# A change to a kernel

A Trainium2 kernel in raw Bass. Each change is traced through the code before it is run; then its result is given, and at the end why.

## The inputs

From the reference program:

~~~python
kernel_name = 'mk_gnn_preln_d1_gnn_r8_4f04fe'
~~~

The reference program's inputs, by name, type and shape:

~~~text
x: float32 [12500, 64]
src: int32 [400000]
dst: int32 [400000]
edge_attr_64: float32 [400000, 64]
L0_gnn_Wo1: float32 [128, 128]
L0_gnn_bo1: float32 [128]
L0_gnn_Wo2: float32 [128, 64]
L0_gnn_bo2: float32 [64]
L0_gnn_Wi1: float32 [128, 128]
L0_gnn_bi1: float32 [128]
L0_gnn_Wi2: float32 [128, 64]
L0_gnn_bi2: float32 [64]
L0_gnn_Wn1: float32 [128, 128]
L0_gnn_bn1: float32 [128]
L0_gnn_Wn2: float32 [128, 64]
L0_gnn_bn2: float32 [64]
~~~

## The kernel

This version passes the check below. Parts that the changes do not touch are left out, as marked.

~~~python
from contextlib import ExitStack
import concourse.bass as bass
from concourse import mybir
P = 128
F32 = mybir.dt.float32
BF16 = mybir.dt.bfloat16
I32 = mybir.dt.int32
U32 = mybir.dt.uint32
U16 = mybir.dt.uint16
ALU = mybir.AluOpType
ACT = mybir.ActivationFunctionType
AX_X = mybir.AxisListType.X
FEAT = 64
HID = 128
TILES = 4
GROUP = TILES * P
WINDOW = 64
EPS = 1e-5
C_SLOT = slice(0, TILES)
C_REL = slice(TILES, 2 * TILES)
C_MASKS = slice(2 * TILES, 4 * TILES)
C_IN = slice(2 * TILES, 4 * TILES, 2)
C_OUT = slice(2 * TILES + 1, 4 * TILES, 2)
C_KEY = slice(4 * TILES, 5 * TILES)
FIELDS = 5 * TILES
class Shapes:
    def __init__(self, n_nodes, n_edges):
        self.nodes, self.edges = n_nodes, n_edges
        self.per_part = -(-n_nodes // P)
        self.padded = self.per_part * P
        self.slots = 2 * self.padded
        self.groups = -(-n_edges // GROUP)
        self.last_e0 = n_edges - GROUP
        self.repeated = GROUP * self.groups - n_edges
        self.blocks = -(-self.groups // P)
        assert self.repeated % TILES == 0 and (self.repeated // TILES) % 32 == 0
        assert self.groups >= 16 and n_edges >= GROUP and WINDOW <= self.padded
def gnn_kernel(nc, x, src, dst, ea, Wo1, bo1, Wo2, bo2, Wi1, bi1, Wi2, bi2, Wn1, bn1, Wn2, bn2, out):
    sh = Shapes(x.shape[0], src.shape[0])
    proj = nc.dram_tensor("proj", (sh.padded, 2 * HID), F32, kind="Internal").ap()
    row_keys = nc.dram_tensor("row_keys", (sh.blocks * P, 2 * GROUP), U16, kind="Internal").ap()
    bases = nc.dram_tensor("bases", (sh.blocks, P), I32, kind="Internal").ap()
    tables = [nc.dram_tensor(f"flow{t}", (sh.slots + P, FEAT), F32, kind="Internal").ap() for t in range(TILES)]
    with ExitStack() as ctx:
        def sb(name, shape, dt=F32):
            return ctx.enter_context(nc.sbuf_tensor(name, shape, dt))
        keep = {
            "zeros": sb("zeros", [P, 2 * sh.per_part * FEAT // (2 * STEP)]),
            "cols": sb("cols", [P, sh.groups, FIELDS]),
            "ident": sb("ident", [P, P]),
            "tri": sb("tri", [P, P]),
            "pid": sb("pid", [P, 1]),
            "spare": sb("spare", [P, 1]),
            "w_edge": sb("w_edge", [P, HID]),
            "w_second": sb("w_second", [P, 2 * FEAT]),
            "w_n1": sb("w_n1", [P, HID]),
            "w_n2": sb("w_n2", [P, FEAT]),
            "b_n1": sb("b_n1", [P, 1]),
            "ones3": sb("ones3", [3, P], BF16),
            "bias3": sb("bias3", [3, B_END], BF16),
            "base_row": sb("base_row", [1, sh.blocks * P], I32),
            "flag": sb("flag", [1, 1], I32),
        }
        tables_zeroed = ctx.enter_context(nc.semaphore("tables_zeroed"))
        x_again = ctx.enter_context(nc.semaphore("x_again"))
        prepare(nc, sh, keep, x, src, dst, Wo1, bo1, Wo2, bo2, Wi1, bi1, Wi2, bi2, Wn1, bn1, Wn2, bn2,
                proj, row_keys, bases, tables, tables_zeroed)
        x_sb = sb("x_kept", [P, sh.per_part, FEAT])
# ... lines 69 to 76 stand in the diff
    for turn in range(first):
        body(turn)
    with eng.Fori(first, turns - 1) as turn:
        body(turn)
    body(turns - 1)
def load_nodes(eng, sh, x, x_sb, loaded):
    J, full = sh.per_part, P - 1
    tail = sh.nodes - full * J
    for a, b in ((0, 112), (112, full)):
        eng.dma_start(x_sb[a:b, :, :], x[a * J:b * J, :].rearrange("(p j) f -> p j f", j=J)).then_inc(loaded, 16)
    for at, rows in ((0, x[full * J:sh.nodes, :]), (tail, x[0:J - tail, :])):
        eng.dma_start(x_sb[full:P, at:at + rows.shape[0], :],
                      rows.rearrange("(p j) f -> p j f", p=1)).then_inc(loaded, 16)
def prepare(nc, sh, keep, x, src, dst, Wo1, bo1, Wo2, bo2, Wi1, bi1, Wi2, bi2, Wn1, bn1, Wn2, bn2,
            proj, row_keys, bases, tables, tables_zeroed):
    cols, ident, tri, pid, spare = (keep[k] for k in ("cols", "ident", "tri", "pid", "spare"))
    NB, J = sh.blocks, sh.per_part
    steps = J // STEP
    turns = steps // 2
    assert J % (2 * STEP) == 0
    whole = (sh.groups - 1) // P
    odd = sh.groups - 1 - whole * P
    zero_runs = 2 * STEP
    zero_len = sh.slots * FEAT // P // zero_runs
    halves = (slice(0, J // 2), slice(J // 2, J))
    FIRST = 4
    with ExitStack() as ctx:
        def sb(name, shape, dt=F32):
            return ctx.enter_context(nc.sbuf_tensor(name, shape, dt))
        def sem(name):
            return ctx.enter_context(nc.semaphore(name))
        src_i = sb("src_i", [P, NB, GROUP], I32)
        dst_i = sb("dst_i", [P, NB, GROUP], I32)
        slot_r = sb("slot_r", [P, NB, GROUP])
# ... lines 111 to 117 stand in the diff
        base_i = sb("base_i", [P, NB], I32)
# ... lines 119 to 125 stand in the diff
        eps = sb("eps", [P, 1])
        total = sb("total", [P, J])
        var = sb("var", [P, J])
        rstd = sb("rstd", [P, J])
# ... lines 130 to 140 stand in the diff
        dst_in = sem("dst_in")
        const_made = sem("const_made")
        zero_made = sem("zero_made")
        chain = sem("chain")
        biases_split = sem("biases_split")
        biases_in = sem("biases_in")
        cleared = sem("cleared")
        centred = sem("centred")
        squared = sem("squared")
        var_made = sem("var_made")
        rooted = sem("rooted")
        rstd_made = sem("rstd_made")
        normed_made = sem("normed_made")
        hT_tr = sem("hT_tr")
        hT_made = sem("hT_made")
        proj_done = sem("proj_done")
        proj_copied = sem("proj_copied")
# ... lines 158 to 174 stand in the diff
            for ids, ids_i, ids_in in ((src, src_i, src_in), (dst, dst_i, dst_in)):
                sp.dma_start(ids_i[:, 0:whole, :],
                             ids[0:whole * P * GROUP].rearrange("(b q e) -> q b e", q=P, e=GROUP)).then_inc(ids_in, 16)
# ... lines 178 to 199 stand in the diff
            pool.memset(ident[:], 0.0).then_inc(cleared, 1)
            pool.memset(tri[:], 1.0).then_inc(cleared, 1)
            pool.memset(keep["ones3"][:], 1.0).then_inc(const_made, 1)
            pool.memset(eps[:], EPS).then_inc(const_made, 1)
            pool.iota(pid[:], pattern=[[0, 1]], base=0, channel_multiplier=1,
                      allow_small_or_imprecise_dtypes=True).then_inc(const_made, 1)
            pool.iota(spare[:], pattern=[[0, 1]], base=sh.slots, channel_multiplier=1,
                      allow_small_or_imprecise_dtypes=True).then_inc(const_made, 1)
            pool.wait_ge(cleared, 2)
            pool.affine_select(out=ident[:], in_=ident[:], compare_op=ALU.not_equal, fill=1.0, base=0,
                               pattern=[[-1, P]], channel_multiplier=1).then_inc(const_made, 1)
            pool.affine_select(out=tri[:], in_=tri[:], compare_op=ALU.is_ge, fill=0.0, base=0,
                               pattern=[[1, P]], channel_multiplier=-1).then_inc(const_made, 1)
            pool.memset(zeros[:], 0.0).then_inc(zero_made, 1)
            pool.wait_ge(rstd_made, 1)
            def norm(turn):
                for r in range(2):
                    s = turn * 2 + r
                    nodes = bass.ds(s * STEP, STEP)
                    if not isinstance(turn, int) or turn > 0:
                        pool.wait_ge(hT_tr, s - 1)
                    pool.tensor_tensor(normed[:, r, :, :], x_sb[:, nodes, :],
                                       rstd[:, nodes].unsqueeze(2).to_broadcast([P, STEP, FEAT]),
                                       ALU.mult).then_inc(normed_made, 1)
# ... lines 224 to 242 stand in the diff
                    act.wait_ge(var_made, 1)
                act.activation(squares, x_sb[:, nodes, :], ACT.Square).then_inc(squared, 1)
            act.wait_ge(var_made, 2)
            act.wait_ge(const_made, N_CONST)
            act.activation(rstd[:], var[:], ACT.Sqrt, scale=1.0 / FEAT, bias=eps[:]).then_inc(rooted, 1)
            def relu_nodes(s, r):
# ... lines 249 to 255 stand in the diff
                    act.wait_ge(proj_done, 2 * s + part + 1)
                    if part == 0 and (not isinstance(s, int) or s >= 2):
                        act.wait_ge(proj_stored[r], turn * 16)
                    act.activation(proj_sb[:, r, tiles, :].rearrange("p t n -> p (t n)"),
                                   ps_proj[:, tiles.start * 2 * HID:tiles.stop * 2 * HID],
                                   ACT.Copy).then_inc(proj_copied, 1)
                act.wait_ge(proj_copied, 2 * s + 2)
                act.dma_start(proj.rearrange("(p j) n -> p (j n)", j=J)[:, bass.ds(s * (STEP * 2 * HID), STEP * 2 * HID)],
                              proj_sb[:, r, :, :].rearrange("p t n -> p (t n)")).then_inc(proj_stored[r], 16)
            def body(turn):
                for r in range(2):
                    s = turn * 2 + r
                    if not isinstance(s, int) or s + 1 < steps:
                        relu_nodes(s + 1, 1 - r)
# ... lines 270 to 277 stand in the diff
            def link(ins):
# ... lines 279 to 292 stand in the diff
                nc.vector.scalar_tensor_tensor(x_sb[:, nodes, :],
                                               total[:, nodes].unsqueeze(2).to_broadcast([P, J // 2, FEAT]),
                                               -1.0 / FEAT, x_sb[:, nodes, :], ALU.mult, ALU.add).then_inc(centred, 1)
            for h, nodes in enumerate(halves):
                dve.wait_ge(squared, h + 1)
                nc.vector.tensor_reduce(var[:, nodes], squares, AX_X, ALU.add).then_inc(var_made, 1)
            dve.wait_ge(src_in, 16 * 4)
            dve.wait_ge(dst_in, 16 * 4)
            nc.vector.tensor_tensor(out_r[:], src_i[:], dst_i[:], ALU.is_lt)
            link(nc.vector.tensor_tensor(in_r[:], src_i[:], dst_i[:], ALU.is_gt))
            dve.wait_ge(rooted, 1)
            nc.vector.reciprocal(rstd[:], rstd[:]).then_inc(rstd_made, 1)
            dve.wait_ge(var_made, 2)
            link(nc.vector.scalar_tensor_tensor(slot_r[:], src_i[:], 2.0, out_r[:], ALU.mult, ALU.add))
            link(nc.vector.scalar_tensor_tensor(key_r, dst_i[:], 2.0, out_r[:], ALU.mult, ALU.add))
            nc.vector.tensor_reduce(dmin[:], dst_i[:], AX_X, ALU.min)
            link(nc.vector.tensor_reduce(dmax[:], dst_i[:], AX_X, ALU.max))
            link(nc.vector.tensor_scalar(dmin[:], dmin[:], float(sh.padded - WINDOW), None, ALU.min))
            nc.vector.tensor_copy(base_i[:], dmin[:]).then_inc(base_made, 1)
            nc.vector.tensor_scalar(base2[:], dmin[:], 2.0, None, ALU.mult)
# ... lines 313 to 348 stand in the diff
                    pe.reg_mov(held, due)
                    pe.reg_mov(held, copied)
                pe.wait_ge(normed_made, 1)
                pe.wait_ge(normed_made, due)
                if not isinstance(s, int) or s >= 1:
                    pe.wait_ge(hT_made, copied)
                for t in range(STEP):
                    last = nc.tensor.transpose(ps_hT[0:FEAT, t * P:(t + 1) * P], normed[:, r, t, :], ident[:])
                last.then_inc(hT_tr, 1)
            def project(s, r):
                pe.wait_ge(hT_made, s + 1)
                for part, tiles in enumerate((range(0, FIRST), range(FIRST, STEP))):
                    if not isinstance(s, int) or s >= 1:
# ... lines 362 to 370 stand in the diff
                    s = turn * 2 + r
                    if not isinstance(s, int) or s + 1 < steps:
                        turn_over(s + 1, 1 - r)
                    project(s, r)
            turn_over(0, 0)
# ... lines 376 to 392 stand in the diff
        self.ring4, self.ring2 = s % 4, s % 2
        self.turn = it + s // 4
def run_steps(eng, groups, lag, step):
    turns = groups // 4
    for i in range(8):
        step(0, i)
    with eng.Fori(2, turns) as it:
        for s in range(4):
            step(it, s)
    for s in range(groups + lag - 4 * turns):
        step(turns, s)
def edge_phase(nc, sh, keep, ea, proj, row_keys, tables, tables_zeroed, x, x_sb, x_again):
    cols, ident, tri, pid, spare = (keep[k] for k in ("cols", "ident", "tri", "pid", "spare"))
    G = sh.groups
    LAG = 3
    with ExitStack() as ctx:
        def sb(name, shape, dt=F32):
            return ctx.enter_context(nc.sbuf_tensor(name, shape, dt))
        def ps(name, shape):
            return ctx.enter_context(nc.psum_tensor(name, shape, F32))
        def sem(name):
            return ctx.enter_context(nc.semaphore(name))
        edges_sb = sb("edges_sb", [P, 4, TILES, FEAT])
        keys_sb = sb("keys_sb", [P, 4, 2, GROUP], U16)
        window = sb("window", [P, 4, HID])
        col = sb("col", [P, 4, FIELDS])
        masked = sb("masked", [P, 2, TILES, 2, FEAT])
        onehot = sb("onehot", [P, 2, GROUP])
        same = sb("same", [P, 4, TILES, P])
        later = sb("later", [P, 4, TILES])
        kept = sb("kept", [P, 2, TILES])
        slot_u = sb("slot_u", [P, 4, TILES], U32)
        key_u = sb("key_u", [P, 2, TILES], U32)
        picked = sb("picked", [P, 2, TILES, HID])
        maskedT = sb("maskedT", [P, 2, GROUP])
        hidden = sb("hidden", [P, 2, GROUP])
        both = sb("both", [P, 2, TILES, 2, FEAT])
        message = sb("message", [P, 2, TILES, FEAT])
        flow_sb = sb("flow_sb", [P, 4, TILES, FEAT])
        ps_t = ps("ps_t", [P, 2, 512])
        ps_h = ps("ps_h", [P, 2, 512])
        ps_z = ps("ps_z", [P, 2, 512])
        ps_f = ps("ps_f", [P, 2, 512])
        edges_in = [sem(f"edges_in{r}") for r in range(4)]
        keys_in = [sem(f"keys_in{r}") for r in range(4)]
        window_in = [sem(f"window_in{r}") for r in range(4)]
        picked_in = [sem(f"picked_in{r}") for r in range(2)]
# ... lines 440 to 456 left out
        block = ctx.enter_context(nc.Block())
        def each_path(eng, program):
            with eng.register("wide_flag") as flag:
                eng.reg_load(flag, keep["flag"][0:1, 0:1])
# ... lines 461 to 465 left out
        def _(sp):
            def program(general):
                def load(it, s):
# ... lines 469 to 472 left out
                    e0 = min(i * GROUP, sh.last_e0) if static else i * GROUP
                    if not static or i >= 4:
                        sp.wait_ge(masked_made, i - 3)
                    sp.dma_start(edges_sb[:, r, :, :].rearrange("p t f -> p (t f)"),
                                 ea[bass.ds(e0, GROUP), :].rearrange("(p t) f -> p (t f)", t=TILES)
                                 ).then_inc(edges_in[r], 16)
                    if not static or i >= 4:
                        sp.wait_ge(same_made, i - 3)
                        if not general:
                            sp.wait_ge(onehot_made, i - 3)
                    sp.dma_start(keys_sb[:, r, :, :].rearrange("p k e -> p (k e)"),
                                 row_keys[bass.ds(i, 1), :].to_broadcast([P, 2 * GROUP])).then_inc(keys_in[r], 16)
                    if not general:
                        base = sp.value_load(keep["base_row"][0:1, bass.ds(i, 1)], min_val=0,
                                             max_val=sh.padded - WINDOW)
                        if not static or i >= 4:
                            sp.wait_ge(first_done, i - 3)
                        sp.dma_start(window[:, r, :],
                                     proj[bass.ds(base, WINDOW), :].rearrange("n (d h) -> (n d) h", d=2)
                                     ).then_inc(window_in[r], 16)
                run_steps(sp, G, 0, load)
            each_path(sp, program)
            load_nodes(sp, sh, x, x_sb, x_again)
        @block.vector
        def _(dve):
            def program(general):
                def step(it, s):
# ... lines 500 to 505 left out
                    if front:
                        if old:
                            dve.wait_ge(kept_made, i - 3)
                        nc.vector.tensor_copy(col[:, r, :],
                                              cols[:, bass.ds(i, 1), :].rearrange("p a k -> p (a k)")
                                              ).then_inc(col_made, 1)
                    if back:
# ... lines 513 to 515 left out
                        nc.vector.scalar_tensor_tensor(
                            both[:, d.ring2, :, :, :].rearrange("p t d f -> p (t d) f"),
                            ps_z[:, d.ring2, :].rearrange("p (m f) -> p m f", f=FEAT), 0.0,
                            col[:, d.ring4, C_MASKS].unsqueeze(2).to_broadcast([P, 2 * TILES, FEAT]),
                            ALU.max, ALU.mult).then_inc(both_made, 1)
                    if front:
# ... lines 522 to 525 left out
                        nc.vector.tensor_tensor(
                            masked[:, g.ring2, :, :, :],
                            edges_sb[:, r, :, :].unsqueeze(2).to_broadcast([P, TILES, 2, FEAT]),
                            col[:, r, C_MASKS].rearrange("p (t d) -> p t d", d=2).unsqueeze(3)
                            .to_broadcast([P, TILES, 2, FEAT]), ALU.mult).then_inc(masked_made, 1)
# ... lines 531 to 533 left out
                        for t in range(TILES):
                            last = nc.vector.scalar_tensor_tensor(
                                same[:, r, t, :], keys_sb[:, r, 0, t * P:(t + 1) * P], col[:, r, t:t + 1],
                                tri[:], ALU.is_equal, ALU.mult, accum_out=later[:, r, t:t + 1])
                        last.then_inc(same_made, 1)
                    if back:
# ... lines 540 to 547 left out
                        nc.vector.scalar_tensor_tensor(
                            kept[:, d.ring2, :], later[:, d.ring4, :], 1.0, col[:, d.ring4, C_REL],
                            ALU.is_equal, ALU.mult).then_inc(kept_made, 1)
                    if front:
                        if general:
# ... lines 553 to 555 left out
                            nc.vector.tensor_copy(key_u[:, g.ring2, :], col[:, r, C_KEY]).then_inc(key_made, 1)
# ... lines 557 to 561 left out
                    if back:
# ... lines 563 to 566 left out
                        nc.vector.tensor_scalar(slot_u[:, d.ring4, :], kept[:, d.ring2, :], spare[:, 0:1], None,
# ... lines 568 to 571 left out
        def _(pe):
            def program(general):
                def step(it, s):
# ... lines 575 to 578 left out
                    if on(a):
# ... lines 580 to 582 left out
                        for t in range(TILES):
                            last = nc.tensor.transpose(
                                ps_t[:, a.ring2, t * P:(t + 1) * P],
                                masked[:, a.ring2, t, :, :].rearrange("p d f -> p (d f)"), ident[:])
                        last.then_inc(transposed, 1)
                    if on(c):
# ... lines 589 to 591 left out
                        nc.tensor.matmul(
                            ps_z[:, c.ring2, :].rearrange("p (t n) -> p t n", t=TILES), keep["ones3"][:],
                            keep["bias3"][:, B_SECOND:B_SECOND + 2 * FEAT].unsqueeze(1).to_broadcast([3, TILES, 2 * FEAT]),
                            start=True, stop=False)
                        for t in range(TILES):
                            last = nc.tensor.matmul(
                                ps_z[:, c.ring2, t * P:(t + 1) * P], hidden[:, c.ring2, t * P:(t + 1) * P],
                                keep["w_second"][:], start=False, stop=(t == TILES - 1))
                        last.then_inc(second_done, 1)
                    if on(b):
# ... lines 602 to 604 left out
                        nc.tensor.matmul(ps_h[:, b.ring2, :], keep["w_edge"][:], maskedT[:, b.ring2, :],
                                         start=True, stop=False)
                        if general:
                            rounds = b.n // 2 if static else it * 2 + (s - 1) // 2
                            pe.wait_ge(picked_in[b.ring2], 16 * TILES * (rounds + 1))
                            for t in range(TILES):
                                last = nc.tensor.matmul(ps_h[:, b.ring2, t * P:(t + 1) * P],
                                                        picked[:, b.ring2, t, :], ident[:],
                                                        start=False, stop=(t == TILES - 1))
                        else:
                            pe.wait_ge(window_in[b.ring4], 16 * (b.turn + 1))
                            pe.wait_ge(onehot_made, b.n + 1)
                            last = nc.tensor.matmul(ps_h[:, b.ring2, :], window[:, b.ring4, :],
                                                    onehot[:, b.ring2, :], start=False, stop=True)
                        last.then_inc(first_done, 1)
                    if on(d):
# ... lines 621 to 624 left out
                        for t in range(TILES):
                            last = nc.tensor.matmul(ps_f[:, d.ring2, t * FEAT:(t + 1) * FEAT], same[:, d.ring4, t, :],
                                                    message[:, d.ring2, t, :], start=True, stop=True)
                        last.then_inc(summed, 1)
# ... lines 629 to 631 left out
        def _(act):
            def program(general):
                def step(it, s):
# ... lines 635 to 638 left out
                    if on(a):
# ... lines 640 to 642 left out
                        act.activation(maskedT[:, a.ring2, :], ps_t[:, a.ring2, :], ACT.Copy).then_inc(maskedT_made, 1)
# ... lines 644 to 646 left out
                            act.wait_ge(second_done, b.n - 1)
                        act.activation(hidden[:, b.ring2, :], ps_h[:, b.ring2, :], ACT.Relu).then_inc(hidden_made, 1)
                    if on(d):
                        act.wait_ge(summed, d.n + 1)
                        if not static or d.n >= 4:
                            for t in range(TILES):
                                act.wait_ge(added[t], 16 * (d.n - 3))
                        act.activation(flow_sb[:, d.ring4, :, :].rearrange("p t f -> p (t f)"),
                                       ps_f[:, d.ring2, 0:TILES * FEAT], ACT.Copy).then_inc(flow_made, 1)
                run_steps(act, G, LAG, step)
            each_path(act, program)
        @block.gpsimd
        def _(pool):
            held = pool.alloc_register("held")
            def value(v):
                if not isinstance(v, int):
                    pool.reg_mov(held, v)
                return v
            def program(general):
                def step(it, s):
                    g, d = Group(it, s), Group(it, s - LAG)
                    static = isinstance(g.n, int)
                    if general and (not static or g.n < G):
                        keys_due, free_due = value(g.n + 1), value(g.n - 1)
                        pool.wait_ge(key_made, 1)
                        pool.wait_ge(key_made, keys_due)
                        if not static or g.n >= 2:
                            pool.wait_ge(first_done, free_due)
                        for t in range(TILES):
                            pool.indirect_dma_start(
                                out=picked[:, g.ring2, t, :], out_offset=None,
                                in_=proj.rearrange("n (d h) -> (n d) h", d=2),
                                in_offset=bass.IndirectOffsetOnAxis(ap=key_u[:, g.ring2, t:t + 1], axis=0),
                            ).then_inc(picked_in[g.ring2], 16)
                    if not static or 0 <= d.n < G:
                        due, added_due = value(d.n + 1), value(16 * d.n)
                        pool.wait_ge(flow_made, 1)
                        pool.wait_ge(flow_made, due)
                        pool.wait_ge(slot_made, due)
                        for t in range(TILES):
                            if not static or d.n >= 1:
                                if t:
                                    pool.wait_ge(flow_made, 1)
                                pool.wait_ge(added[t], added_due)
                            pool.indirect_dma_start(
                                out=tables[t],
                                out_offset=bass.IndirectOffsetOnAxis(ap=slot_u[:, d.ring4, t:t + 1], axis=0),
# ... lines 694 to 700 stand in the diff
def node_phase(nc, sh, keep, x_sb, x_again, tables, out):
    ident = keep["ident"]
    J = sh.per_part
    steps = J // STEP
    turns = steps // 2
    LOT = STEP * 2 * FEAT
    full = P - 1
    tail = sh.nodes - full * J
    pieces = [(0, (steps // 2) * STEP, steps // 2), ((steps // 2) * STEP, (steps - 1) * STEP, steps - 1),
              ((steps - 1) * STEP, J, steps)]
    with ExitStack() as ctx:
        def sb(name, shape, dt=F32):
            return ctx.enter_context(nc.sbuf_tensor(name, shape, dt))
        def ps(name, shape):
            return ctx.enter_context(nc.psum_tensor(name, shape, F32))
        def sem(name):
            return ctx.enter_context(nc.semaphore(name))
        parts = sb("parts", [P, 2, TILES, LOT])
        pairs = sb("pairs", [P, 2, 2, LOT])
        flow = sb("flow", [P, 2, STEP, 2 * FEAT])
        flowT = sb("flowT", [P, 2, STEP * P])
        hid = sb("hid", [P, 2, STEP * P])
        outs = sb("outs", [P, J, FEAT])
        ps_flow = ps("ps_flow", [P, 2 * 512])
        ps_hid = ps("ps_hid", [P, 2 * 512])
        ps_out = ps("ps_out", [P, 2, 512])
        parts_in = [sem(f"parts_in{r}") for r in range(2)]
        front_made = sem("front_made")
        back_made = sem("back_made")
        flow_added = sem("flow_added")
        flow_tr = sem("flow_tr")
        flowT_made = sem("flowT_made")
        hid_done = sem("hid_done")
        hid_made = sem("hid_made")
        out_done = sem("out_done")
        out_made = sem("out_made")
        out_stored = sem("out_stored")
        block = ctx.enter_context(nc.Block())
        flat = [t[0:sh.slots, :].rearrange("(p j) f -> p (j f)", p=P) for t in tables]
        def lagged(eng, lag, step):
            def body(turn):
                for r in range(2):
                    step(turn * 2 + r, r, turn)
            run_turns(eng, turns, body, first=2)
            for s in range(steps, steps + lag):
                step(s, s % 2, s // 2)
        @block.sync
        def _(sp):
            def load(s, r, turn):
                if not isinstance(s, int) or s >= 2:
                    sp.wait_ge(front_made, s - 1)
                    sp.wait_ge(back_made, s - 1)
                for t in range(TILES):
                    sp.dma_start(parts[:, r, t, :], flat[t][:, bass.ds(s * LOT, LOT)]).then_inc(parts_in[r], 16)
            lagged(sp, 0, load)
# ... lines 756 to 765 left out
        def _(dve):
            dve.wait_ge(x_again, 16 * 4)
            def step(s, r, turn):
                static = isinstance(s, int)
                if not static or s < steps:
# ... lines 771 to 775 left out
                if not static or s >= 3:
                    j = s - 3
                    dve.wait_ge(out_done, s - 2)
                    nc.vector.scalar_tensor_tensor(
                        outs[:, bass.ds(j * STEP, STEP), :],
                        ps_out[:, 1 - r, 0:STEP * FEAT].rearrange("p (t f) -> p t f", f=FEAT),
                        0.0, x_sb[:, bass.ds(j * STEP, STEP), :], ALU.max, ALU.add).then_inc(out_made, 1)
                if not static or s < steps:
# ... lines 784 to 791 left out
        def _(pe):
            def step(s, r, turn):
                static = isinstance(s, int)
                if not static or s < steps:
# ... lines 796 to 798 left out
                    for t in range(STEP):
                        last = nc.tensor.transpose(ps_flow[:, t * P:(t + 1) * P], flow[:, r, t, :], ident[:])
                    last.then_inc(flow_tr, 1)
                if not static or 1 <= s <= steps:
# ... lines 803 to 805 left out
                    for a, b in ((0, 512), (512, STEP * P)):
                        last = nc.tensor.matmul(ps_hid[:, a:b], keep["w_n1"][:], flowT[:, 1 - r, a:b],
                                                start=True, stop=True)
                    last.then_inc(hid_done, 1)
                if not static or s >= 2:
# ... lines 811 to 813 left out
                    nc.tensor.matmul(ps_out[:, r, 0:STEP * FEAT].rearrange("p (t n) -> p t n", t=STEP),
                                     keep["ones3"][:],
                                     keep["bias3"][:, B_NODE:B_NODE + FEAT].unsqueeze(1).to_broadcast([3, STEP, FEAT]),
                                     start=True, stop=False)
                    for t in range(STEP):
                        last = nc.tensor.matmul(ps_out[:, r, t * FEAT:(t + 1) * FEAT], hid[:, r, t * P:(t + 1) * P],
                                                keep["w_n2"][:], start=False, stop=(t == STEP - 1))
                    last.then_inc(out_done, 1)
            lagged(pe, 2, step)
        @block.scalar
        def _(act):
# ... lines 825 to 837 left out
            def step(s, r, turn):
                static = isinstance(s, int)
                if not static or s < steps:
# ... lines 841 to 843 left out
                    act.activation(flowT[:, r, :], ps_flow[:, 0:STEP * P], ACT.Copy).then_inc(flowT_made, 1)
                if not static or 1 <= s <= steps:
# ... lines 846 to 848 left out
                    act.activation(hid[:, 1 - r, :], ps_hid[:, 0:STEP * P], ACT.Relu,
                                   bias=keep["b_n1"][:]).then_inc(hid_made, 1)
            lagged(act, 1, step)
            for piece in pieces:
# ... lines 853 to 856 left out
def kernel(**inputs):
# ... lines 858 to 863 left out
    for name in _INS:
        a = _np.ascontiguousarray(inputs[name])
        arrays[f"in_{name}"] = a
        args.append(nc.dram_tensor(f"in_{name}", a.shape, _mybir.dt.from_np(a.dtype), kind="ExternalInput").ap())
    shape = inputs["x"].shape
    args.append(nc.dram_tensor("out", shape, _mybir.dt.float32, kind="ExternalOutput").ap())
# ... lines 870 to 872 left out
~~~

## The check

Each version is built for the chip and then run in the instruction-level simulator with its race detector on. The run must end, and the outputs must be finite and agree with the reference within bounds. A version can fail by a data race, a semaphore race, a deadlock, NaN or inf, wrong values, a read of memory that it has not written, or a refusal by the build. The simulator fills memory that was never written with NaN and refuses most reads of bytes that still belong to an earlier tile.

## Change 1, to the kernel above

~~~diff
--- before.py
+++ after.py
@@ -69,8 +69,7 @@
         edge_phase(nc, sh, keep, ea, proj, row_keys, tables, tables_zeroed, x, x_sb, x_again)
         node_phase(nc, sh, keep, x_sb, x_again, tables, out)
 B_SECOND = 0
-B_FIRST = 2 * FEAT
-B_NODE = B_FIRST + 2 * HID
+B_NODE = 2 * FEAT
 B_END = B_NODE + FEAT
 STEP = 7
 def run_turns(eng, turns, body, first=1):
@@ -111,7 +110,7 @@
         in_r = sb("in_r", [P, NB, GROUP])
         out_r = sb("out_r", [P, NB, GROUP])
         key_r = src_i[:].bitcast(F32)
-        rows_u = sb("rows_u", [P, 2, 2, GROUP], U16)
+        rows_u = dst_i[:].bitcast(U16).rearrange("q b (k e) -> q b k e", k=2)
         dmin = sb("dmin", [P, NB])
         dmax = sb("dmax", [P, NB])
         base2 = sb("base2", [P, NB])
@@ -119,7 +118,7 @@
         wide = sb("wide", [P, NB])
         wide1 = sb("wide1", [P, 1])
         wide_all = sb("wide_all", [1, 1])
-        w_node = sb("w_node", [FEAT, 2 * HID])
+        w_node = sb("w_node", [P, 2 * HID])
         b_row = sb("b_row", [1, B_END])
         b_rest = sb("b_rest", [1, B_END])
         b_parts = sb("b_parts", [1, 3, B_END], BF16)
@@ -130,11 +129,10 @@
         x_sb = sb("x_sb", [P, J, FEAT])
         squares = slot_r[:].rearrange("q b e -> q (b e)")[:, 0:J // 2 * FEAT].rearrange("p (j f) -> p j f", f=FEAT)
         normed = sb("normed", [P, 2, STEP, FEAT])
-        hT = sb("hT", [FEAT, 2, STEP, P])
+        hT = sb("hT", [P, 2, STEP, P])
         proj_sb = sb("proj_sb", [P, 2, STEP, 2 * HID])
         ps_hT = ctx.enter_context(nc.psum_tensor("ps_hT", [P, 2 * 512], F32))
         ps_proj = ctx.enter_context(nc.psum_tensor("ps_proj", [P, 4 * 512], F32))
-        ps_col = ctx.enter_context(nc.psum_tensor("ps_col", [P, 2 * 512], F32))
         weights_in = sem("weights_in")
         x_in = sem("x_in")
         src_in = sem("src_in")
@@ -158,17 +156,24 @@
         proj_stored = [sem(f"proj_stored{r}") for r in range(2)]
         base_made = sem("base_made")
         rows_made = sem("rows_made")
-        rows_stored = [sem(f"rows_stored{r}") for r in range(2)]
+        rows_stored = sem("rows_stored")
+        padded = sem("padded")
+        b_first_in = sem("b_first_in")
         bases_out = sem("bases_out")
         bases_in = sem("bases_in")
         fields_made = sem("fields_made")
         col_tr = sem("col_tr")
-        col_copied = sem("col_copied")
+        col_copied = [sem("col_copied_dve"), sem("col_copied_act")]
         flag_tr = sem("flag_tr")
         block = ctx.enter_context(nc.Block())
-        N_WEIGHTS = 14
+        N_WEIGHTS = 12
         N_CONST = 6
         zeros = keep["zeros"]
+        kinds = (C_SLOT, C_IN, C_OUT, C_KEY)
+        column_sets = [(b * len(kinds) + k, b, min(P, sh.groups - b * P), kind)
+                       for b in range(NB) for k, kind in enumerate(kinds)]
+        def column_psum(n, q):
+            return ps_proj[:, 512 * (n % 4):512 * (n % 4) + 512].rearrange("p (t q) -> p q t", t=TILES)[:, 0:q, :]
         @block.sync
         def _(sp):
             load_nodes(sp, sh, x, x_sb, x_in)
@@ -178,22 +183,30 @@
                 for at, n, e0 in ((0, odd, whole * P * GROUP), (odd, 1, sh.last_e0), (odd + 1, P - odd - 1, 0)):
                     sp.dma_start(ids_i[at:at + n, whole, :],
                                  ids[e0:e0 + n * GROUP].rearrange("(q e) -> q e", e=GROUP)).then_inc(ids_in, 16)
-            for b in range(NB):
-                sp.wait_ge(rows_made, b + 1)
-                sp.dma_start(row_keys[b * P:(b + 1) * P, :],
-                             rows_u[:, b % 2, :, :].rearrange("q k e -> q (k e)")).then_inc(rows_stored[b % 2], 16)
+            sp.wait_ge(zero_made, 1)
+            pieces = [(table, c) for table in tables for c in range(zero_runs // 2)]
+            def clear(n):
+                table, c = pieces[n]
+                if n >= 2:
+                    sp.wait_ge(tables_zeroed, 16 * (n - 1))
+                sp.dma_start(table[0:sh.slots, :].rearrange("(p c r) f -> p c (r f)", p=P, c=zero_runs)[:, 2 * c:2 * c + 2, :],
+                             zeros[:].unsqueeze(1).to_broadcast([P, 2, zero_len])).then_inc(tables_zeroed, 16)
+            early = len(pieces) * 3 // 4
+            for n in range(early):
+                clear(n)
             with nc.allow_non_contiguous_dma(reason="one base a group, once"):
                 sp.wait_ge(base_made, 1)
                 sp.dma_start(bases.rearrange("b q -> q b"), base_i[:]).then_inc(bases_out, 16)
-            sp.wait_ge(zero_made, 1)
-            for table in tables:
-                sp.dma_start(table[0:sh.slots, :].rearrange("(p c r) f -> p c (r f)", p=P, c=zero_runs),
-                             zeros[:].unsqueeze(1).to_broadcast([P, zero_runs, zero_len])).then_inc(tables_zeroed, 16)
-                sp.dma_start(table[sh.slots:sh.slots + P, :], zeros[:, 0:FEAT]).then_inc(tables_zeroed, 16)
+            sp.wait_ge(rows_made, 1)
+            sp.dma_start(row_keys.rearrange("(b q) k -> q b k", q=P),
+                         rows_u.rearrange("q b k e -> q b (k e)")).then_inc(rows_stored, 16)
             sp.wait_ge(bases_out, 16)
             sp.dma_start(keep["base_row"][:], bases.rearrange("(a b) q -> a (b q)", a=1)).then_inc(bases_in, 16)
-            for r in range(2):
-                sp.wait_ge(rows_stored[r], 16 * ((NB + 1 - r) // 2))
+            for n in range(early, len(pieces)):
+                clear(n)
+            for table in tables:
+                sp.dma_start(table[sh.slots:sh.slots + P, :], zeros[:, 0:FEAT]).then_inc(tables_zeroed, 16)
+            sp.wait_ge(rows_stored, 16)
             sp.wait_ge(bases_in, 16)
         @block.gpsimd
         def _(pool):
@@ -224,19 +237,20 @@
             run_turns(pool, turns, norm)
         @block.scalar
         def _(act):
-            for at, b in ((B_SECOND, bi2), (B_SECOND + FEAT, bo2), (B_FIRST, bi1), (B_FIRST + HID, bo1), (B_NODE, bn2)):
+            for at, b in ((B_SECOND, bi2), (B_SECOND + FEAT, bo2), (B_NODE, bn2)):
                 act.dma_start(b_row[:, at:at + b.shape[0]], b.rearrange("(a n) -> a n", a=1)).then_inc(weights_in, 16)
             for dst_ap, src_ap in (
-                (w_node[:, 0:HID], Wi1[0:FEAT, :]), (w_node[:, HID:2 * HID], Wo1[0:FEAT, :]),
+                (w_node[0:FEAT, 0:HID], Wi1[0:FEAT, :]), (w_node[0:FEAT, HID:2 * HID], Wo1[0:FEAT, :]),
                 (keep["w_edge"][0:FEAT, :], Wi1[FEAT:2 * FEAT, :]), (keep["w_edge"][FEAT:P, :], Wo1[FEAT:2 * FEAT, :]),
                 (keep["w_second"][:, 0:FEAT], Wi2), (keep["w_second"][:, FEAT:2 * FEAT], Wo2),
                 (keep["w_n1"][:], Wn1), (keep["w_n2"][:], Wn2),
                 (keep["b_n1"][:], bn1.rearrange("(p a) -> p a", a=1)),
             ):
                 act.dma_start(dst_ap, src_ap).then_inc(weights_in, 16)
-            act.wait_ge(biases_split, 3)
-            for k in range(3):
-                act.dma_start(keep["bias3"][k:k + 1, :], b_parts[:, k, :]).then_inc(biases_in, 16)
+            act.wait_ge(padded, 1)
+            for at, b in ((0, bi1), (HID, bo1)):
+                act.dma_start(w_node[FEAT:FEAT + 1, at:at + HID],
+                              b.rearrange("(a n) -> a n", a=1)).then_inc(b_first_in, 16)
             for h, nodes in enumerate(halves):
                 act.wait_ge(centred, h + 1)
                 if h:
@@ -249,7 +263,7 @@
                 act.wait_ge(hT_tr, s + 1)
                 if not isinstance(s, int) or s >= 2:
                     act.wait_ge(proj_done, 2 * s - 2)
-                act.activation(hT[:, r, :, :].rearrange("p t n -> p (t n)"), ps_hT[0:FEAT, 0:STEP * P],
+                act.activation(hT[0:FEAT, r, :, :].rearrange("p t n -> p (t n)"), ps_hT[0:FEAT, 0:STEP * P],
                                ACT.Relu).then_inc(hT_made, 1)
             def step(s, r, turn):
                 for part, tiles in enumerate((slice(0, FIRST), slice(FIRST, STEP))):
@@ -270,8 +284,17 @@
                     step(s, r, turn)
             relu_nodes(0, 0)
             run_turns(act, turns, body)
+            for n, b, q, kind in column_sets:
+                if n % 2:
+                    act.wait_ge(col_tr, n + 1)
+                    act.activation(cols[:, b * P:b * P + q, kind], column_psum(n, q),
+                                   ACT.Copy).then_inc(col_copied[1], 1)
+            act.wait_ge(biases_split, 3)
+            for k in range(3):
+                act.dma_start(keep["bias3"][k:k + 1, :], b_parts[:, k, :]).then_inc(biases_in, 16)
             for r in range(2):
                 act.wait_ge(proj_stored[r], 16 * turns)
+            act.wait_ge(biases_in, 16 * 3)
         @block.vector
         def _(dve):
             links = [0]
@@ -279,14 +302,9 @@
                 links[0] += 1
                 ins.then_inc(chain, 1)
                 dve.wait_ge(chain, links[0])
-            dve.wait_ge(weights_in, 16 * N_WEIGHTS)
-            nc.vector.tensor_copy(b_parts[:, 0, :], b_row[:]).then_inc(biases_split, 1)
-            dve.wait_ge(biases_split, 1)
-            link(nc.vector.tensor_tensor(b_rest[:], b_row[:], b_parts[:, 0, :], ALU.subtract))
-            nc.vector.tensor_copy(b_parts[:, 1, :], b_rest[:]).then_inc(biases_split, 1)
-            dve.wait_ge(biases_split, 2)
-            link(nc.vector.tensor_tensor(b_rest[:], b_rest[:], b_parts[:, 1, :], ALU.subtract))
-            nc.vector.tensor_copy(b_parts[:, 2, :], b_rest[:]).then_inc(biases_split, 1)
+            nc.vector.memset(w_node[FEAT:P, :], 0.0).then_inc(padded, 1)
+            link(nc.vector.memset(hT[FEAT:P, :, :, :], 0.0))
+            nc.vector.memset(hT[FEAT:FEAT + 1, :, :, :], 1.0).then_inc(padded, 1)
             dve.wait_ge(x_in, 16 * 4)
             for nodes in halves:
                 link(nc.vector.tensor_reduce(total[:, nodes], x_sb[:, nodes, :], AX_X, ALU.add))
@@ -313,36 +331,40 @@
             link(nc.vector.tensor_tensor(wide[:], dmax[:], dmin[:], ALU.subtract))
             nc.vector.tensor_reduce(wide1[:], wide[:], AX_X, ALU.max).then_inc(fields_made, 1)
             for b in range(NB):
-                if b >= 2:
-                    dve.wait_ge(rows_stored[b % 2], 16 * (b // 2))
-                nc.vector.tensor_copy(rows_u[:, b % 2, 0, :].rearrange("q (t p) -> q p t", t=TILES),
+                nc.vector.tensor_copy(rows_u[:, b, 0, :].rearrange("q (t p) -> q p t", t=TILES),
                                       slot_r[:, b, :].rearrange("q (p t) -> q p t", t=TILES))
-                nc.vector.tensor_scalar(rows_u[:, b % 2, 1, :].rearrange("q (t p) -> q p t", t=TILES),
-                                        key_r[:, b, :].rearrange("q (p t) -> q p t", t=TILES),
-                                        base2[:, b:b + 1], None, ALU.subtract).then_inc(rows_made, 1)
-            n = 0
-            for b in range(NB):
-                q = min(P, sh.groups - b * P)
-                for kind in (C_SLOT, C_IN, C_OUT, C_KEY):
+                last = nc.vector.tensor_scalar(rows_u[:, b, 1, :].rearrange("q (t p) -> q p t", t=TILES),
+                                               key_r[:, b, :].rearrange("q (p t) -> q p t", t=TILES),
+                                               base2[:, b:b + 1], None, ALU.subtract)
+            last.then_inc(rows_made, 1)
+            dve.wait_ge(weights_in, 16 * N_WEIGHTS)
+            nc.vector.tensor_copy(b_parts[:, 0, :], b_row[:]).then_inc(biases_split, 1)
+            dve.wait_ge(biases_split, 1)
+            link(nc.vector.tensor_tensor(b_rest[:], b_row[:], b_parts[:, 0, :], ALU.subtract))
+            nc.vector.tensor_copy(b_parts[:, 1, :], b_rest[:]).then_inc(biases_split, 1)
+            dve.wait_ge(biases_split, 2)
+            link(nc.vector.tensor_tensor(b_rest[:], b_rest[:], b_parts[:, 1, :], ALU.subtract))
+            nc.vector.tensor_copy(b_parts[:, 2, :], b_rest[:]).then_inc(biases_split, 1)
+            for n, b, q, kind in column_sets:
+                if n % 2 == 0:
                     dve.wait_ge(col_tr, n + 1)
-                    got = ps_col[:, 512 * (n % 2):512 * (n % 2) + 512].rearrange("p (t q) -> p q t", t=TILES)[:, 0:q, :]
-                    def field(k):
-                        return cols[:, b * P:b * P + q, k]
                     if kind == C_SLOT:
-                        nc.vector.tensor_scalar(field(C_REL), got, spare[:, 0:1], None, ALU.subtract)
-                    nc.vector.tensor_copy(field(kind), got).then_inc(col_copied, 1)
-                    n += 1
+                        nc.vector.tensor_scalar(cols[:, b * P:b * P + q, C_REL], column_psum(n, q), spare[:, 0:1], None,
+                                                ALU.subtract)
+                    nc.vector.tensor_copy(cols[:, b * P:b * P + q, kind], column_psum(n, q)).then_inc(col_copied[0], 1)
             dve.wait_ge(flag_tr, 1)
             link(nc.vector.tensor_reduce(wide_all[:], ps_hT[0:1, 0:P], AX_X, ALU.max))
             nc.vector.tensor_scalar(keep["flag"][:], wide_all[:], float(WINDOW - 1), None, ALU.is_gt)
-            dve.wait_ge(col_copied, n)
+            for copied in col_copied:
+                dve.wait_ge(copied, len(column_sets) // 2)
             nc.vector.memset(cols[0:sh.repeated // TILES, sh.groups - 1, C_MASKS], 0.0)
         @block.tensor
         def _(pe):
             held = pe.alloc_register("held")
             pe.wait_ge(const_made, N_CONST)
             pe.wait_ge(weights_in, 16 * N_WEIGHTS)
-            pe.wait_ge(biases_in, 16 * 3)
+            pe.wait_ge(padded, 2)
+            pe.wait_ge(b_first_in, 16 * 2)
             def turn_over(s, r):
                 due, copied = s + 1, s
                 if not isinstance(s, int):
@@ -362,9 +384,7 @@
                         pe.wait_ge(proj_copied, 2 * s - 1 + part)
                     for t in tiles:
                         o = ps_proj[:, t * 2 * HID:(t + 1) * 2 * HID]
-                        nc.tensor.matmul(o, keep["ones3"][:], keep["bias3"][:, B_FIRST:B_FIRST + 2 * HID],
-                                         start=True, stop=False)
-                        last = nc.tensor.matmul(o, hT[:, r, t, :], w_node[:], start=False, stop=True)
+                        last = nc.tensor.matmul(o, hT[:, r, t, :], w_node[:], start=True, stop=True)
                     last.then_inc(proj_done, 1)
             def body(turn):
                 for r in range(2):
@@ -376,17 +396,16 @@
             run_turns(pe, turns, body)
             pe.wait_ge(fields_made, 1)
             nc.tensor.transpose(ps_hT[0:1, 0:P], wide1[:], ident[:]).then_inc(flag_tr, 1)
-            n = 0
-            for b in range(NB):
-                for field in (slot_r[:], in_r[:], out_r[:], key_r):
-                    if n >= 2:
-                        pe.wait_ge(col_copied, n - 1)
-                    for t in range(TILES):
-                        last = nc.tensor.transpose(ps_col[:, 512 * (n % 2) + t * P:512 * (n % 2) + (t + 1) * P],
-                                                   field[:, b, :].rearrange("q (p t) -> q t p", t=TILES)[:, t, :],
-                                                   ident[:])
-                    last.then_inc(col_tr, 1)
-                    n += 1
+            pe.wait_ge(proj_copied, 2 * steps)
+            fields = (slot_r[:], in_r[:], out_r[:], key_r)
+            for n, b, q, kind in column_sets:
+                if n >= 4:
+                    pe.wait_ge(col_copied[n % 2], (n - 4) // 2 + 1)
+                for t in range(TILES):
+                    last = nc.tensor.transpose(ps_proj[:, 512 * (n % 4) + t * P:512 * (n % 4) + (t + 1) * P],
+                                               fields[n % 4][:, b, :].rearrange("q (p t) -> q t p", t=TILES)[:, t, :],
+                                               ident[:])
+                last.then_inc(col_tr, 1)
 class Group:
     def __init__(self, it, s):
         self.n = it * 4 + s
@@ -694,7 +713,7 @@
                                 in_=flow_sb[:, d.ring4, t, :], in_offset=None, compute_op=ALU.add,
                             ).then_inc(added[t], 16)
                 run_steps(pool, G, LAG, step)
-            pool.wait_ge(tables_zeroed, 16 * 2 * TILES)
+            pool.wait_ge(tables_zeroed, 16 * (STEP + 1) * TILES)
             each_path(pool, program)
             for t in range(TILES):
                 pool.wait_ge(added[t], 16 * G)
~~~

### Trace

1. Hunks in order.
   - Constants: B_FIRST goes, B_NODE=128, B_END=192.
   - `rows_u` becomes a U16 view of `dst_i`.
   - `w_node` and `hT` grow to 128 partitions.
   - `ps_col` is dropped.
   - Semaphores: `rows_stored` becomes one, `padded` and `b_first_in` are new, `col_copied` becomes two. N_WEIGHTS=12. `column_sets` and `column_psum` use four banks of `ps_proj`.
   - SP: the table clears are cut into pieces, reordered and throttled on `tables_zeroed`; there is one `row_keys` store.
   - ACT: `bi1` and `bo1` go to row 64 of `w_node`, odd column copies are added, and the bias3 loads move late.
   - DVE: pad memsets come first, the bias split moves late, even column copies stay.
   - PE: one matmul per projection tile, and columns go through `ps_proj`.
   - Pool: the final `tables_zeroed` value becomes 16*(STEP+1)*TILES.

2. Biases. `b_row` receives bi2 at 0, bo2 at 64 and bn2 at 128, 64 values each, so all 192 are written. Transfers on `weights_in` are 3+9=12, which equals N_WEIGHTS. The bias3 loads wait for `biases_split` 3, and ACT ends with `act.wait_ge(biases_in, 16 * 3)`, so `b_parts` is not freed under the DMA. PE no longer reads bias3 in this phase.

3. Projection padding. `w_node[FEAT:P]` is zeroed with `padded` +1, `hT[FEAT:P]` is zeroed under `link`, then row 64 of hT is set to 1 with `padded` +1. ACT waits for `padded` 1 before it loads bi1 and bo1 into row 64 of `w_node`. Can the second increment meet that first wait? The second memset is issued after the chain wait, behind the first on the strict FIFO DVE queue, so no. PE waits for `padded` 2 and `b_first_in` 32, the total of both loads. The Relu writes only `hT[0:FEAT]`, so the ones stay. K=128 then gives W·h plus the bias, and rows 65 to 127 are zero times zero. The order [bi1|bo1] matches [Wi1|Wo1]. Values hold.

4. `rows_u` over `dst_i`. One block is 512 int32 = 2048 bytes = 1024 U16 = (2,512). Readers of `dst_i` are out_r, in_r, key_r, dmin and dmax, all earlier on DVE; `link(nc.vector.tensor_reduce(dmax...` waits for the last. The row writes read `slot_r` and `key_r` (in `src_i`), not `dst_i`. Base2 lies before the linked `wide`. `rows_made` now fires on the last write of all blocks, and SP waits for 1. The single store maps (b q) rows to q b, which agrees with the old row order. `rows_stored` has one increment of 16, waited in full.

5. Columns. For n=0..3 PE first waits for `proj_copied` 2*steps, so every projection bank has been read. At n=4, bank 0 needs `col_copied[0]` ≥ 1, the DVE copy of n=0; at n=5, `col_copied[1]` ≥ 1, the ACT copy of n=1; at n=6, `col_copied[0]` ≥ 2, the copy of n=2. The formula (n-4)//2+1 fits. Even n are slot and out on DVE, odd n are in and key on ACT; the fields list has the same order. DVE reads the C_SLOT bank twice, with the increment on the second. At one time PE, ACT and DVE hold different banks, by these waits.

   The final waits are 2*NB on each semaphore, and that is what each gets. The memset of C_MASKS follows both. `spare` is reached through `rooted`, since ACT waits for const_made before the Sqrt.

6. Is there a deadlock? DVE makes the bias split before the column copies, ACT asks for `biases_split` after its copies, and PE's columns need only fields_made, proj_copied and the copies. SP waits for zero_made, issued by Pool before it asks for rstd_made. base_made needs only src and dst, whose loads SP issued earlier. No cycle.

7. Table clears. zero_len = 2*per_part*64/14, and the kept `zeros` has the same width. The pieces are 4 tables × 7 pairs = 28, plus 4 tail stores = 32. Pool waits for 16*8*4 = 512 = 32*16. Coverage is whole: c=0..6 gives runs 0 to 13. `early` = 21, the other 7 come later.

8. The throttle: `if n >= 2: sp.wait_ge(tables_zeroed, 16 * (n - 1))`, while each piece ends with `.then_inc(tables_zeroed, 16)`.
   - n=0: no wait, issued. n=1: no wait, issued. Both are in flight on one semaphore.
   - n=2: wait for 16. Which DMA gives the 16? Piece 0 complete gives it, piece 1 complete gives it, and so does a mix of their engine increments.
   - n=3: wait for 32 with pieces 0, 1, 2 issued; any two of the three, or shares, can meet it.
   - n=20: wait for 304 with 320 possible; the missing 16 can belong to any piece not yet known complete.

   Does the SP queue order them? The Trainium skill's page "DMA: Bandwidth & Descriptors" says completion is not FIFO per issuing engine, and that two DMAs in flight sharing one semaphore let such a wait pass on the later one's increments; it asks for one semaphore per slot in flight.

   No other wait on SP between the `early` pieces orders piece n-2 before piece n-1.

9. Does the ambiguous wait harm data? The pieces write disjoint table bytes and read a constant `zeros`; the order does not matter, and Pool's 512 is the sum of all. So neither values nor a data race suffer. As a semaphore matter, though, the wait can be met by different increments, which the check names as a failure of its own. Elsewhere the printed code keeps waits on intermediate values serialised: `proj_stored[r]` and `edges_in[r]` are split by ring, and `added[t]` is awaited before the next add. The old `rows_stored` was split by parity as well. The throttle is the one place that breaks this.

10. Remaining places. `bases_out`, `bases_in` and `b_first_in` are awaited only at their totals. The four tail stores add to `tables_zeroed` after the last throttled wait, at n=27 for 416, and do not feed it. SBUF loses 4096 bytes for `rows_u`. The `hT` and `w_node` starts at partitions 0 and 64 are quadrant starts.

11. Weighing: the values, aliasing, banks and counts close. One fault stands: among the `early` pieces, from n=2 on, `tables_zeroed` is awaited at an intermediate value with two unordered DMAs in flight on it. It is in the program on every schedule, and it is met early, during the clears. The forecast is a semaphore race. The doubt is whether the detector orders DMAs of one queue, or ignores a wait that guards no bytes; then the version would pass.

Verdict before the run: it fails with a semaphore race (chance of passing: 30 in 100).

### Result

The version failed with a semaphore race.

~~~text
SemaphoreRace: SP (I-68) waits for semaphore $100 tables_zeroed >= 16, which can be met by SP (I-65) (incremented it to 16) and also by SP (I-66) (incremented it to 32): on hardware the wait may pass after either.
~~~

## Trying a fix

Steps 8 and 11 found this. The message's `tables_zeroed >= 16` is the throttle's wait at n=2; I-65 and I-66 are likely pieces 0 and 1. The repair must let each wait be met by one set of pieces alone: a semaphore for each parity does this and keeps two clears in flight.

~~~diff
--- before.py
+++ after.py
@@ -62,5 +62,5 @@
             "flag": sb("flag", [1, 1], I32),
         }
-        tables_zeroed = ctx.enter_context(nc.semaphore("tables_zeroed"))
+        tables_zeroed = [ctx.enter_context(nc.semaphore(f"tables_zeroed{r}")) for r in range(2)]
         x_again = ctx.enter_context(nc.semaphore("x_again"))
         prepare(nc, sh, keep, x, src, dst, Wo1, bo1, Wo2, bo2, Wi1, bi1, Wi2, bi2, Wn1, bn1, Wn2, bn2,
@@ -189,7 +189,7 @@
                 table, c = pieces[n]
                 if n >= 2:
-                    sp.wait_ge(tables_zeroed, 16 * (n - 1))
+                    sp.wait_ge(tables_zeroed[n % 2], 16 * (n // 2))
                 sp.dma_start(table[0:sh.slots, :].rearrange("(p c r) f -> p c (r f)", p=P, c=zero_runs)[:, 2 * c:2 * c + 2, :],
-                             zeros[:].unsqueeze(1).to_broadcast([P, 2, zero_len])).then_inc(tables_zeroed, 16)
+                             zeros[:].unsqueeze(1).to_broadcast([P, 2, zero_len])).then_inc(tables_zeroed[n % 2], 16)
             early = len(pieces) * 3 // 4
             for n in range(early):
@@ -205,6 +205,6 @@
             for n in range(early, len(pieces)):
                 clear(n)
-            for table in tables:
-                sp.dma_start(table[sh.slots:sh.slots + P, :], zeros[:, 0:FEAT]).then_inc(tables_zeroed, 16)
+            for t, table in enumerate(tables):
+                sp.dma_start(table[sh.slots:sh.slots + P, :], zeros[:, 0:FEAT]).then_inc(tables_zeroed[t % 2], 16)
             sp.wait_ge(rows_stored, 16)
             sp.wait_ge(bases_in, 16)
@@ -714,5 +714,6 @@
                             ).then_inc(added[t], 16)
                 run_steps(pool, G, LAG, step)
-            pool.wait_ge(tables_zeroed, 16 * (STEP + 1) * TILES)
+            for zeroed in tables_zeroed:
+                pool.wait_ge(zeroed, 16 * (STEP + 1) * TILES // 2)
             each_path(pool, program)
             for t in range(TILES):
~~~

Piece n now waits for all n // 2 earlier pieces of its parity, and no other increment of that semaphore is in flight. Each parity receives 14 pieces and 2 tail stores, so Pool's 256 on each is the full total. The tail stores follow every throttled wait. One more semaphore is needed, and a left-out use of `tables_zeroed` would break. A fault hidden behind the early stop is the larger doubt. Chance of passing: 87 in 100.

The patched version passed the check.

The run confirms that the split ends the race and that 256 on each semaphore is reached; it was not run on a chip. It also meets the doubts about a left-out use of `tables_zeroed` and a hidden fault: neither stopped this check. The patch cures the fault. Up to two clears stay in flight, but piece n can no longer start on the completion of piece n-1 alone. The tail stores stay outside the throttle.

## Why change 1 failed

The deciding rule is in the message: a wait that different increments can meet fails. The Trainium skill's DMA page gives the ground, as step 8 cites it. The kernel before the change awaited `tables_zeroed` only at its total, `16 * 2 * TILES`, so nothing was ambiguous.

On a chip the wait could pass early, but by the code it guards no bytes: the pieces are disjoint, `zeros` stays constant, and Pool awaited all 512. Only the checker objects; not run on a chip.

The trace in hindsight. The verdict before the run was right, and step 8 decided it. Step 3 has a slip: "The second memset is issued after the chain wait". The second memset, of `hT[FEAT:P, ...]`, makes the chain increment; the third, of the ones, follows that wait and carries the second `padded` increment. Its conclusion stands. Step 6 has another: it says that base_made "needs only src and dst". On DVE the copy that increments `base_made` also stands behind the waits for `x_in`, `squared` and `rooted`, and ACT makes `rooted` only after Pool's `const_made`. None of these needs a later SP instruction, so there is still no cycle.

The result settles both doubts of step 11 for this wait: the detector does not take the increments of these two DMAs of one queue as ordered, and it objects even where no bytes are guarded. The aliasing, column and padding code also stands in the patched version, which passed. Step 9 leaned on left-out lines for `edges_in[r]`: its increments are printed, its wait is not.

To carry over. When a change adds a throttle over DMAs that share one semaphore, look at each intermediate wait and ask which increments it does not count. Each of those must be ordered after the wait, or after the increments that the wait counts. Where one is ordered after neither, as here, one semaphore for each slot in flight settles it. The check asks for this even where the wait guards no data.
